# A change to a kernel

A Trainium2 kernel in raw Bass. Each change is traced through the code before it is run; then its result is given, and at the end why.

## The inputs

The reference program's inputs, by name, type and shape:

~~~text
x: float32 [12500, 64]
src: int32 [200000]
dst: int32 [200000]
edge_attr_16: float32 [200000, 16]
edge_attr_32: float32 [200000, 32]
edge_weight: float32 [200000]
L1_gnn_u: float32 [16, 1]
L1_gnn_W1: float32 [97, 128]
L1_gnn_b1: float32 [128]
L1_gnn_W2: float32 [128, 64]
L1_gnn_b2: float32 [64]
L2_gnn_W1: float32 [64, 64]
L2_gnn_b1: float32 [64]
L2_gnn_W2: float32 [64, 64]
L2_gnn_b2: float32 [64]
L3_gnn_W_node: float32 [64, 64]
L3_gnn_W_edge: float32 [16, 4]
L3_gnn_attn_src: float32 [4, 16]
L3_gnn_attn_dst: float32 [4, 16]
L3_gnn_ln_gamma: float32 [64]
L3_gnn_ln_beta: float32 [64]
~~~

## The kernel

This version passes the check below. Parts that the changes do not touch are left out, as marked.

~~~python
import concourse.bass as bass
from concourse import mybir
from contextlib import ExitStack
P = 128
N_NODES, N_EDGES, D = 12500, 200000, 64
KN = -(-N_NODES // P)
NP = KN * P
J = 16
Q = 4
NB = -(-N_EDGES // (P * 2 * J))
L = NB * 2 * J
R = 4
NBLK = 2 * NB
CHUNKS = tuple((c, min(c + P, L)) for c in range(0, L, P))
TURNS, REST = NBLK // R, NBLK % R
EP = P * L
E32, E16, HEADS, HID = 32, 16, 4, 128
HD = D // HEADS
LOW = 128
HIGH = NP // LOW
TW = D + E32 + 1
W01 = D + 2 * E32
W3 = D + HEADS
W3S = D + 2 * HEADS
HS = HD + 1
GT = 4
PARTS = ((0, 28), (28, 56), (56, 84), (84, KN))
# ... lines 28 to 33 left out
ADDED = {
    "state": 2 * NB, "stored0": 16 * NB, "stored1": 16 * NB,
# ... lines 36 to 39 left out
    "onehots": 2 * NB, "onehots_used": 2 * NB, "flag": 1, "flagrow": 1, "chain": (J - 1) * NBLK,
}
PASSES, CONVS = ("src", "c1", "c2", "at"), ("c1", "c2", "at")
ORDER = dict.fromkeys(ADDED, PASSES)
ORDER.update(dict.fromkeys((*(f"gathered{r}" for r in range(R)), "table", "table_out", "chain"),
                           CONVS))
ORDER.update(dict.fromkeys(("onehots", "onehots_used"), ("dst", "src")))
ORDER.update(dict.fromkeys(("flag", "flagrow"), ("dst", "src")))
def upto(stage, name):
    return ORDER[name].index(stage) * ADDED[name]
# ... lines 50 to 63 left out
NORM_STEPS = ("centre", "square", "var", "scale")
# ... lines 65 to 76 left out
class Steps:
# ... lines 78 to 81 left out
    def done(self, ins):
        ins.then_inc(self.sem, 1)
# ... lines 84 to 91 left out
def program(nc, a, out):
    with ExitStack() as ctx:
        def sb(name, shape, dt=f32):
            return ctx.enter_context(nc.sbuf_tensor(name, shape, dt))
        def ps(name, shape):
            return ctx.enter_context(nc.psum_tensor(name, shape, f32))
# ... lines 98 to 102 left out
        adst_at_start = dram("adst_at_start", (EP, HEADS))
# ... lines 104 to 108 left out
        table = {"c1": dram("table_c1", (NP, D)), "c2": dram("table_c2", (NP, D)),
                 "at": dram("table_at", (NP, W3))}
        adst_table = dram("adst_table", (NP, HEADS))
        bound = {(o, w): dram(f"{w}_{o}", (HIGH, LOW)) for o in ("src", "dst") for w in ("start", "end")}
        x = sb("x", [P, KN * D])
        hrows = sb("hrows", [P, KN * W3])
# ... lines 115 to 118 left out
        digits = {(o, w): sb(f"{w}_{o}", [P, L + J], bf16) for o in ("src", "dst") for w in ("hi", "lo")}
        same_dst = sb("same_dst", [P, L])
# ... lines 121 to 130 left out
        conv_rows = hrows[:, KN * HEADS:KN * HEADS + KN * D]
        before = sb("before", [P, P])
        after = sb("after", [P, P])
# ... lines 134 to 138 left out
        nstart = {o: sb(f"nstart_{o}", [P, KN]) for o in ("src", "dst")}
        nend = {o: sb(f"nend_{o}", [P, KN]) for o in ("src", "dst")}
        has = {o: sb(f"has_{o}", [P, KN]) for o in ("src", "dst")}
        end_i = {o: sb(f"end_i_{o}", [P, KN], i32) for o in ("src", "dst")}
# ... lines 143 to 146 left out
        flagrow = {o: sb(f"flagrow_{o}", [P, P]) for o in ("src", "dst")}
# ... lines 148 to 157 left out
        first_end = {o: sb(f"first_end_{o}", [P, 1]) for o in ("src", "dst")}
        fix_from = {o: sb(f"fix_from_{o}", [P, 1], i32) for o in ("src", "dst")}
        fix_to = {o: sb(f"fix_to_{o}", [P, 1], i32) for o in ("src", "dst")}
        fix_tmp = sb("fix_tmp", [P, 2])
        fix_rows = sb("fix_rows", [P, W01])
        fix_exp = sb("fix_exp", [P, 2 * HEADS])
# ... lines 164 to 174 left out
        wedge = sb("wedge", [P, J // 2 * HEADS])
# ... lines 176 to 180 left out
        first_adst = sb("first_adst", [P, HEADS])
# ... lines 182 to 186 left out
        def carve(tensor, parts, dt=f32):
            at, got = 0, {}
            for name, size in parts:
                got[name] = tensor[:, at:at + size]
                at += size
            assert at <= tensor.shape[1], at
            return got
        cut = carve(arena_b, [("onehot", 2 * J * (LOW + HIGH) // 2), *((f"rows{r}", J * TW) for r in range(R)),
# ... lines 195 to 202 left out
        hi_in = [cut[f"hi{h}"].bitcast(bf16)[0:HIGH, :] for h in range(2)]
        early = carve(arena_a, [("zeros", J * D), ("ih", Q * HIGH // 2), ("il", Q * LOW // 2),
                                ("xs0", J * D), ("xs1", J * D), ("xb0", J * D), ("xb1", J * D),
                                ("ids0", J * P), ("ids1", J * P), ("hi_t1", J * P)])
        ranking = carve(hrows, [("snap0", J * LOW), ("snap1", J * LOW), ("hi_t0", J * P)])
# ... lines 208 to 213 left out
        hi_turned = early["hi_t1"].bitcast(bf16)[:, 0:len(CHUNKS) * P]
        zeros = early["zeros"]
        xs = [early[f"xs{h}"].rearrange("p (j f) -> p j f", f=D) for h in range(2)]
        xb = [early[f"xb{h}"].rearrange("p (j f) -> p j f", f=D) for h in range(2)]
        iota_hi = early["ih"].bitcast(bf16).rearrange("p (n t) -> p n t", t=Q)
        iota_lo = early["il"].bitcast(bf16).rearrange("p (n t) -> p n t", t=Q)
        def in_groups(table):
            return table.rearrange("p (g n) t -> p g n t", g=1).to_broadcast([P, J // Q, table.shape[1], Q])
        def spread(digit, n):
            return digit.rearrange("p (g o t) -> p g o t", o=1, t=Q).to_broadcast([P, J // Q, n, Q])
        def one(onehot, k):
            return onehot[:, k // Q, :, k % Q]
        late = carve(hrows, [(f"tb{h}", J * TW) for h in range(R)])
        tb = [late[f"tb{h}"].rearrange("p (j f) -> p j f", f=TW) for h in range(R)]
# ... lines 228 to 250 stand in the diff
                S[name] = sem(name)
            return S[name]
        mrep = chunk_max_t[:, 0:W3S]
        work = carve(arena_b, [("t0", GT * P), ("t1", GT * P), ("r0", GT * P), ("r1", GT * P),
                               ("y", PK * D), ("y1", PK * D), ("s", PK * D), ("adst", KN * HEADS), ("e", PK * HEADS)])
        block = ctx.enter_context(nc.Block())
        def by_head(rows3):
            return rows3[:, :, 0:W3].rearrange("p k (c d) -> p k c d", d=HS)
        def slots(name):
            return late[name].rearrange("p (c j) -> p c j", j=J + 1)
        def rows_of(dram_ap, w):
            return dram_ap[0:EP, :].rearrange("(p l) w -> p (l w)", p=P)
        def scattered(n):
# ... lines 264 to 267 left out
        def _(sp):
            src_v = a["src"].rearrange("(p l) -> p l", p=P)
            dst_v = a["dst"].rearrange("(p l) -> p l", p=P)
# ... lines 271 to 282 left out
            sp.dma_start(rows_of(adst_at_start, HEADS).rearrange("p (n z) -> p n z", n=7),
                         bf(zeros[:, 0:L * HEADS // 7], 7)).then_inc(s("zeroed"), 16)
            for g, rows_g in states.items():
# ... lines 286 to 300 left out
            for two in range(2):
                half = slice(two * D, (two + 1) * D)
                sp.dma_start(wc["c1"][half, half], a["L2_W1"]).then_inc(wl, 16)
                sp.dma_start(wc["c2"][half, half], a["L2_W2"]).then_inc(wl, 16)
                sp.dma_start(wc["at"][half, half], a["W_node"]).then_inc(wl, 16)
                sp.dma_start(bc1[half, :], col(a["L2_b1"])).then_inc(wl, 16)
            sp.dma_start(bc2[:, :], rep(a["L2_b2"])).then_inc(wl, 16)
            sp.wait_ge(s("wedge_zero"), 1)
            for j in range(J // 2):
                sp.dma_start(wedge[j * E16:(j + 1) * E16, j * HEADS:(j + 1) * HEADS], a["W_edge"])\
# ... lines 311 to 317 left out
            for to, held in ((ids_rows, ids_turned), (hi_rows, hi_turned)):
                sp.dma_start(to[0:whole, :].rearrange("(c t) p -> t c p", t=P),
                             held[:, 0:whole].rearrange("t (c p) -> t c p", p=P)).then_inc(s("ids_out"), 16)
                sp.dma_start(to[whole:L, :], held[0:rest, whole:whole + P]).then_inc(s("ids_out"), 16)
            for n, o in enumerate(("dst", "src")):
# ... lines 323 to 340 left out
            for n in range(NBLK):
# ... lines 342 to 352 left out
            load_a32(NBLK - 1)
            for n in range(NBLK, NBLK + R):
# ... lines 355 to 363 left out
            def body(i, blocks=R, more=True):
                for h in range(blocks):
                    if more:
                        if later(i) or h >= 2:
                            sp.wait_ge(s("state"), i * R + h - 1)
# ... lines 369 to 371 left out
            def write_src(b, h):
                sp.wait_ge(s("state"), b + 1)
# ... lines 374 to 385 left out
            def write(i, h, g, w):
                sp.wait_ge(s("state"), upto(g, "state") + i * 2 + h + 1)
# ... lines 388 to 394 left out
            for g, w in (("c1", D), ("c2", D), ("at", W3S)):
                tw = W3 if g == "at" else D
                for p in range(len(PARTS)):
                    c0, c1 = columns(p)
                    sp.wait_ge(s("table"), upto(g, "table") + p + 1)
# ... lines 400 to 403 left out
                if g == "at":
                    sp.dma_start(adst_table.rearrange("(p k) w -> p (k w)", p=P), work["adst"])\
                      .then_inc(s("adst_table_out"), 16)
                    sp.wait_ge(s("adst_scattered"), 16 * KN)
                    sp.dma_start(arena_b[:, 0:L * HEADS], rows_of(adst_at_start, HEADS))\
# ... lines 409 to 412 left out
                if g == "at":
                    for n in range(3):
                        load_a16(n)
                    for n in range(NBLK):
                        write(n // 2, n % 2, g, w)
                        if n + 3 < NBLK:
# ... lines 419 to 429 left out
        def _(pool):
# ... lines 431 to 451 left out
            first_ends("dst", dst_i[:, 1:2])
            for n in range(NBLK):
# ... lines 454 to 461 left out
            def node_states(g, w, o):
                for h in range(2):
                    pool.wait_ge(s(f"stored{h}"), upto(g, f"stored{h}") + 16 * NB)
                pool.indirect_dma_start(out=fix_rows[:, 0:w], out_offset=None, in_=states[g],
                                        in_offset=AT(ap=fix_from[o][:, 0:1], axis=0)).then_inc(s("fix_in"), 16)
                pool.wait_ge(s("chunk_end"), upto(g, "chunk_end") + 1)
                pool.wait_ge(s("fixed"), upto(g, "fixed") + 1)
# ... lines 469 to 471 left out
                pool.wait_ge(s("fix_out"), upto(g, "fix_out") + 16)
# ... lines 473 to 483 left out
            for g, w in (("c1", D), ("c2", D), ("at", W3)):
                if g == "at":
                    for p in range(len(PARTS)):
                        pool.wait_ge(s("table"), upto("at", "table") + p + 1)
                        for k in range(*columns(p)):
                            pool.indirect_dma_start(out=adst_at_start, out_offset=AT(ap=start_i[:, k:k + 1], axis=0),
                                                    in_=work["adst"][:, k * HEADS:(k + 1) * HEADS], in_offset=None,
                                                    bounds_check=EP - 1, oob_is_err=False)\
                                .then_inc(s("adst_scattered"), 16)
                    pool.wait_ge(s("adst_table_out"), 16)
                    pool.indirect_dma_start(out=first_adst[:, :], out_offset=None, in_=adst_table,
                                            in_offset=AT(ap=dst_i[:, 1:2], axis=0))\
                        .then_inc(s("first_adst_in"), 16)
# ... lines 497 to 503 stand in the diff
                        pool.indirect_dma_start(out=gb[r][:, k * w:(k + 1) * w], out_offset=None, in_=table[g],
                                                in_offset=AT(ap=src_i[:, n * J + k:n * J + k + 1], axis=0))\
                            .then_inc(s(f"gathered{r}"), 16)
                node_states(g, W3S if g == "at" else D, "dst")
        roots = [0]
        def rstd(act, p):
            c0, c1 = columns(p)
            roots[0] += 1
            act.wait_ge(s("var"), roots[0])
            act.activation(stat2[:, c0:c1], stat2[:, c0:c1], ACT.Sqrt).then_inc(s("root"), 1)
        def turned_act(act, g, p, i):
            n, rows_in, q = turned_size(g, p, i), (3 * E32 if g == "mlp" else P), (FIRST[g, p] + i) % 2
            act.wait_ge(s("turned"), FIRST[g, p] + i + 1)
            to, got = work[f"t{q}"][0:rows_in, 0:n * P], bank[1 + q][0:rows_in, 0:n * P]
            if g == "c2":
                ins = act.activation(to, got, ACT.Relu, bias=bc1[:, 0:1])
            else:
                ins = act.activation(to, got, ACT.Copy)
            ins.then_inc(s("group_t"), 1)
        def hidden_act(act, p, i):
            n, at = groups(p)[i][1], FIRST_MLP["mlp", p] + i
            act.wait_ge(s("mlp_hid"), at + 1)
            act.activation(work[f"r{at % 2}"][:, 0:n * P], bank[3 + at % 2][:, 0:n * P], ACT.Relu, bias=b1[:, 0:1])\
               .then_inc(s("mlp_r"), 1)
        def dense_act(act, g, p):
            for i in range(len(groups(p))):
                turned_act(act, g, p, i)
        def attention_act(act):
            def mask_of(n):
                act.activation(msk[n % 2][:, 0:HEADS * (J + 1)].rearrange("p (c j) -> p c j", j=J + 1)[:, :, 1:J + 1],
                               bf(same_dst[:, n * J:(n + 1) * J], HEADS), ACT.Copy).then_inc(s("at_mask"), 1)
            def edges_turned(n):
                act.wait_ge(s("edges_turned"), n + 1)
# ... lines 537 to 545 stand in the diff
                        act.wait_ge(s("at_args"), n)
                    mask_of(n + 1)
# ... lines 548 to 556 stand in the diff
            act.wait_ge(s("at_fix_args"), 1)
            act.activation(fix_exp[:, :], fix_exp[:, :], ACT.Exp).then_inc(s("at_fix_exp"), 1)
        @block.scalar
        def _(act):
            for c, (t0, t1) in enumerate(CHUNKS):
                w = t1 - t0
                act.wait_ge(s("ids_spread"), 2 * c + 1)
                act.activation(ids_turned[0:w, c * P:(c + 1) * P], bank[1 + c % 3][0:w, 0:P], ACT.Copy)\
                    .then_inc(s("ids_copied"), 1)
                act.wait_ge(s("ids_spread"), 2 * c + 2)
                act.activation(hi_turned[0:w, c * P:(c + 1) * P], bank[4 + c % 3][0:w, 0:P], ACT.Copy)\
                    .then_inc(s("ids_copied"), 1)
            act.wait_ge(s("w_loaded"), 16)
            act.activation(decay[:, :], decay[:, :], ACT.Exp, scale=-1.0).then_inc(s("decay_ready"), 1)
            def snapped(n):
                act.wait_ge(s("hist_added"), n + 1)
                for q in range(J // Q):
                    ins = act.activation(snap[n % 2][:, q * Q * LOW:(q + 1) * Q * LOW], hist4[q], ACT.Copy)
                ins.then_inc(s("snap_ready"), 1)
            def hi_t_of(n):
# ... lines 577 to 580 left out
                act.activation(hi_t[n % 2], digit, ACT.Relu, bias=ones[0:HIGH, 0:1], scale=-1.0)\
# ... lines 582 to 584 left out
            for n in range(NBLK):
                if n + 1 < NBLK:
# ... lines 587 to 590 left out
                for k in range(J):
# ... lines 592 to 594 left out
                    ins = act.activation(rows[n % R][:, k, 0:D], xb[n % 2][:, k, :], ACT.Copy, scale=decay[:, t:t + 1])
                ins.then_inc(s("scaled"), 1)
# ... lines 597 to 599 left out
            for g, p in DENSE:
# ... lines 601 to 608 left out
                elif (g, p) == ("c1", len(PARTS) - 2):
# ... lines 610 to 622 left out
        def _(pe):
            for n, o in enumerate(("dst", "src")):
                if n == 0:
                    pe.wait_ge(s("consts"), 1)
                    pe.wait_ge(s("ids_ready"), 1)
                    for c, (t0, t1) in enumerate(CHUNKS):
                        if c >= 3:
                            pe.wait_ge(s("ids_copied"), 2 * (c - 3) + 2)
                        pe.matmul(bank[1 + c % 3][0:t1 - t0, 0:P], src_f[:, t0:t1], ident[:, :], start=True, stop=True,
                                  is_transpose=True).then_inc(s("ids_spread"), 1)
                        pe.matmul(bank[4 + c % 3][0:t1 - t0, 0:P], digits["src", "hi"][:, t0:t1], ident_b[:, :],
# ... lines 634 to 637 left out
                streams = 1 if o == "dst" else J
                if o == "dst":
# ... lines 640 to 643 left out
                def body(i):
                    for h in range(2):
                        pe.wait_ge(s("onehots"), upto(o, "onehots") + i * 2 + h + 1)
                        for k in range(J):
                            last = pe.matmul(hist[k % streams], one(oh_hi[h], k), one(oh_lo[h], k), start=False, stop=False)
                        last.then_inc(s("onehots_used"), 1)
                turns(pe, body)
                if o == "dst":
                    last = pe.matmul(hist[0], zero_b[:, 0:HIGH], zero_b[:, 0:LOW], start=False, stop=True)
                else:
                    for q in range(J // Q):
                        last = pe.matmul(hist4[q], zero_b[:, 0:HIGH], bf(zero_b[:, 0:LOW], Q), start=False, stop=True)
                last.then_inc(s("hist_ready"), 1)
# ... lines 657 to 659 left out
                if o == "dst":
# ... lines 661 to 664 left out
            for q in range(J // Q):
                last = pe.matmul(hist4[q], ident[0:HIGH, 0:HIGH], bases[:, q * Q * LOW:(q + 1) * Q * LOW], start=True,
                                 stop=True)
            last.then_inc(s("hist_added"), 1)
            for n in range(NBLK):
# ... lines 670 to 672 left out
                for k in range(J):
                    last = pe.matmul(hist[k], one(oh_hi[h], k), one(oh_lo[h], k), start=False, stop=True,
                                     skip_group_check=True)
                last.then_inc(s("hist_added"), 1)
                pe.wait_ge(s("hi_t_ready"), n + 1)
                for q in range(J // Q):
                    if n:
                        pe.wait_ge(s("selected"), (n - 1) * (J // Q) + q + 1)
                    for k in range(q * Q, (q + 1) * Q):
                        at = slice(k * P, (k + 1) * P)
                        last = pe.matmul(p_cnt[q][:, k % Q * P:(k % Q + 1) * P], hi_t[h][:, at], snap[h][:, at],
                                         start=True, stop=True)
                    last.then_inc(s("counted"), 1)
            def flagrow_src():
                pe.wait_ge(s("flag"), upto("src", "flag") + 1)
                pe.matmul(p_small[:, 128:256], ones[:, :], diag[:, :], start=True, stop=True)\
                  .then_inc(s("flagrow"), 1)
            def carries(g, w):
                pe.wait_ge(s("chunk_end"), upto(g, "chunk_end") + 1)
# ... lines 692 to 698 left out
                pe.wait_ge(s("carry_t"), upto(g, "carry_t") + 1)
# ... lines 700 to 708 left out
            def turn_group(g, p, i):
# ... lines 710 to 713 left out
                for t in range(n):
                    rows_in = source(g, c0 + t * (1 if g == "mlp" else 2))
                    last = pe.matmul(bank[1 + q][0:rows_in.shape[1], t * P:(t + 1) * P], rows_in, ident[:, :],
                                     start=True, stop=True, is_transpose=True)
                last.then_inc(s("turned"), 1)
            def dense(g, p):
# ... lines 720 to 722 left out
                for i in range(len(groups(p))):
# ... lines 724 to 726 left out
                    if g == "mlp":
                        m = FIRST_MLP[g, p] + i
                        pe.matmul(bank[3 + m % 2][:, 0:n * P], w1[:, :], turned, start=True, stop=True)\
# ... lines 730 to 737 left out
                    for t in range(n):
                        w_out = w.shape[1]
                        last = pe.matmul(bank[5 + at % 2][:, t * w_out:(t + 1) * w_out], turned[:, t * P:(t + 1) * P], w[:, :],
                                         start=True, stop=True)
                    last.then_inc(s("prod"), 1)
# ... lines 743 to 753 left out
            half = J // 2 * E16
            def turn_edges(n):
# ... lines 756 to 759 left out
                for m in range(2):
                    last = pe.matmul(p_turned[h][:, m * P:(m + 1) * P], a16[h][:, m * half:(m + 1) * half], ident[:, :],
                                     start=True, stop=True, is_transpose=True)
                last.then_inc(s("edges_turned"), 1)
            pe.wait_ge(s("at_begun"), 1)
            pe.wait_ge(s("wedge_in"), 16 * (J // 2))
            for n in range(NBLK):
# ... lines 767 to 770 left out
                for m in range(2):
                    last = pe.matmul(p_score[n % 2][:, m * J // 2 * HEADS:(m + 1) * J // 2 * HEADS],
                                     a16t[n % 2][:, m * P:(m + 1) * P], wedge[:, :], start=True, stop=True)
                last.then_inc(s("edges_scored"), 1)
            carries("at", W3S)
        @block.vector
        def _(v):
            chain = [0]
            def link(ins):
                chain[0] += 1
                ins.then_inc(s("v_chain"), 1)
                v.wait_ge(s("v_chain"), chain[0])
# ... lines 783 to 803 left out
            for o, ids in (("dst", dst_i[:, 1:L + 1]), ("src", src_in)):
                link(v.tensor_scalar(t_i, ids, LOW - 1, None, ALU.bitwise_and))
                link(v.tensor_copy(digits[o, "lo"][:, 0:L], t_i))
                link(v.tensor_scalar(t_i, ids, -LOW, None, ALU.bitwise_and))
                link(v.tensor_copy(digits[o, "hi"][:, 0:L], t_i))
                for w in ("hi", "lo"):
                    link(v.memset(digits[o, w][:, L:L + J], 0.0))
# ... lines 811 to 813 left out
            link(v.tensor_tensor(same_dst[:, :], dst_i[:, 1:L + 1], dst_i[:, 0:L], ALU.is_equal))
# ... lines 815 to 832 left out
            def of_dst():
                link(v.tensor_tensor(degree[:, :], nend["dst"][:, :], nstart["dst"][:, :], ALU.subtract))
                link(v.tensor_scalar(degree[:, :], degree[:, :], 1.0, None, ALU.add))
                tell("degree_ready")
                link(v.tensor_scalar(tmpk[:, :], has["dst"][:, :], -NOWHERE, NOWHERE, ALU.mult, ALU.add))
                link(v.tensor_tensor(tmpk[:, :], tmpk[:, :], nstart["dst"][:, :], ALU.add))
# ... lines 839 to 841 left out
                link(v.tensor_tensor(flag[:, :], flag[:, :], same_dst[:, 0:1], ALU.mult))
# ... lines 843 to 845 left out
                v.wait_ge(s("flagrow"), upto("dst", "flagrow") + 1)
                link(v.tensor_copy(flagrow["dst"][:, :], p_small[:, 128:256]))
            for n, o in enumerate(("dst", "src")):
                def body(i):
                    for h in range(2):
                        if later(i):
                            v.wait_ge(s("onehots_used"), upto(o, "onehots_used") + i * 2 + h - 1)
                        elif n:
                            v.wait_ge(s("onehots_used"), NB * 2)
                        at = bass.ds(blk(i, h) * J, J)
                        v.tensor_tensor(oh_hi[h], in_groups(iota_hi), spread(digits[o, "hi"][:, at], HIGH), ALU.is_equal)
                        v.tensor_tensor(oh_lo[h], in_groups(iota_lo), spread(digits[o, "lo"][:, at], LOW), ALU.is_equal)\
# ... lines 858 to 862 left out
                if o == "dst":
# ... lines 864 to 884 left out
                if o == "dst":
                    of_dst()
            def onehots_of(n):
                h, at = n % 2, slice(n * J, (n + 1) * J)
                v.tensor_tensor(oh_hi[h], in_groups(iota_hi), spread(digits["src", "hi"][:, at], HIGH), ALU.is_equal)
                v.tensor_tensor(oh_lo[h], in_groups(iota_lo), spread(digits["src", "lo"][:, at], LOW), ALU.is_equal)\
# ... lines 891 to 895 left out
            def stage_a(n, q):
                h = n % 2
                for k in range(q * Q, (q + 1) * Q):
                    t = n * J + k
                    old = xb[h][:, k - 1, :] if k else xb[1 - h][:, J - 1, :] if n else first_row[:, :]
                    if t:
                        v.wait_ge(s("v_tiles"), t)
                    v.scalar_tensor_tensor(out=xb[h][:, k, :], in0=old, scalar=same_dst[:, t:t + 1],
# ... lines 904 to 927 left out
            for n in range(NBLK + 1):
                if n < NBLK:
# ... lines 930 to 934 left out
                for q in range(J // Q):
                    if n < NBLK:
# ... lines 937 to 941 left out
                if n + 1 < NBLK:
# ... lines 943 to 945 left out
            fix_index("dst", same_dst[:, 0:1])
# ... lines 947 to 952 left out
            WS = D + E32
# ... lines 954 to 957 left out
            def caps(h, step):
                if step == 0:
# ... lines 960 to 962 left out
            for ins in same_src(0, edge_ends[:, 0:1]):
                link(ins)
            link(caps(0, 0))
            link(caps(0, 1))
            def body(i, blocks=R):
                c2.turn(i)
                for h in range(blocks):
# ... lines 970 to 973 left out
                    if later(i) or h:
                        v.wait_ge(s("state"), i * R + h)
                    for k in range(J):
                        new = st[q][:, k * W01:(k + 1) * W01]
                        if k:
                            old = st[q][:, (k - 1) * W01:k * W01]
                        elif not later(i) and h == 0:
                            old = chunk_end[:, :]
                        else:
                            old = st[1 - q][:, (J - 1) * W01:J * W01]
# ... lines 984 to 993 left out
                        xk = c2.done(v.scalar_tensor_tensor(out=new[:, 0:WS], in0=old[:, 0:WS],
# ... lines 995 to 998 left out
                        ins = v.scalar_tensor_tensor(out=new[:, WS:W01], in0=old[:, WS:W01],
                                                     scalar=cap_blk[:, q, k:k + 1],
                                                     in1=tb[h][:, k, D:WS], op0=ALU.min, op1=ALU.max)
                        if k < J - 1:
                            mk = c2.done(ins)
                        else:
                            ins.then_inc(s("state"), 1)
                assert blocks < R or c2.k == c2.per, (c2.k, c2.per)
            turns(v, body, NB * 2 // R)
            body(NB * 2 // R, 2)
            def chunk_ends(g, w):
                v.wait_ge(s("state"), upto(g, "state") + NB * 2)
# ... lines 1011 to 1019 left out
            v.wait_ge(s("flagrow"), upto("src", "flagrow") + 1)
            v.wait_ge(s("end_t"), upto("src", "end_t") + 1)
            link(v.tensor_copy(flagrow["src"][:, :], p_small[:, 128:256]))
# ... lines 1023 to 1031 left out
            v.wait_ge(s("carry"), upto("src", "carry") + 1)
# ... lines 1033 to 1053 left out
            def norm_step(step, p, y3, z3):
                c0, c1 = columns(p)
                s3 = local("s", p)
                mean, var = stat1[:, c0:c1], stat2[:, c0:c1]
                if step == "centre":
                    link(v.tensor_reduce(mean, y3, AX.X, ALU.add))
                    link(v.tensor_scalar(mean, mean, 1.0 / D, None, ALU.mult))
                elif step == "square":
                    link(v.tensor_tensor(z3, y3, bc(mean, D), ALU.subtract))
                    link(v.tensor_tensor(s3, z3, z3, ALU.mult))
                elif step == "var":
                    link(v.tensor_reduce(var, s3, AX.X, ALU.add))
# ... lines 1066 to 1072 left out
            def layer_norm(p, y3, z3):
                for step in NORM_STEPS:
                    norm_step(step, p, y3, z3)
# ... lines 1076 to 1079 left out
            link(v.tensor_tensor(tmpk[:, :], nend["src"][:, :], nstart["src"][:, :], ALU.subtract))
# ... lines 1081 to 1084 left out
            def take_group(g, p, i, to_rows):
                (c0, n), at = groups(p)[i], FIRST[g, p] + i
                v.wait_ge(s("prod"), at + 1)
                to_rows(c0, n, bank[5 + at % 2][:, 0:n * D]).then_inc(s("out_read"), 1)
# ... lines 1089 to 1105 left out
            def in_heads(c0, n, prod):
                to = hrows[:, c0 * W3:(c0 + n) * W3].rearrange("p (t c) -> p t c", c=W3)
                return v.tensor_copy(by_head(to)[:, :, :, 0:HD], prod.rearrange("p (t c d) -> p t c d", c=HEADS, d=HD))
# ... lines 1109 to 1117 left out
            def after_mlp(p, step):
                y3 = local("y1" if p % 2 else "y", p)
                if step == "centre":
                    link(v.tensor_tensor(y3, y3, part(x, p), ALU.add))
                norm_step(step, p, y3, part(x, p))
                if step == "scale":
                    tell("rows_made")
            def beside_takes(steps, g, p, to_rows):
                for i in range(max(len(steps), len(groups(p)))):
                    if i < len(steps):
                        do, p_of, step = steps[i]
                        do(p_of, step)
# ... lines 1130 to 1132 left out
            def before_mlp(p, step):
                norm_step(step, p, part(x, p), part(x, p))
            last = len(PARTS) - 1
            from_src(0)
            for p in range(len(PARTS)):
                steps = [(after_mlp, p - 1, step) for step in NORM_STEPS if p]
                steps += [(before_mlp, p, step) for step in NORM_STEPS]
                beside_takes(steps, "mlp", p, add_bias(p))
                if p < last:
                    from_src(p + 1)
                    if p:
                        take("c1", p - 1, by_dinv)
                        tell("table")
                else:
                    beside_takes([(after_mlp, p, step) for step in NORM_STEPS], "c1", p - 1, by_dinv)
# ... lines 1148 to 1201 stand in the diff
                for n in range(NBLK):
                    h, r = n % 2, n % R
                    if n >= 2:
                        v.wait_ge(s(f"stored{h}"), upto(g, f"stored{h}") + 16 * (n // 2))
                    if n:
                        v.wait_ge(s("state"), upto(g, "state") + n)
                    v.wait_ge(s(f"gathered{r}"), upto(g, f"gathered{r}") + (n // R + 1) * (16 * J))
                    for k in range(J):
                        if k:
                            old = st[h][:, (k - 1) * D:k * D]
                            v.wait_ge(s("chain"), chained)
                        elif n == 0:
                            old = chunk_end[:, 0:D]
                        else:
                            old = st[1 - h][:, (J - 1) * D:J * D]
                        e = n * J + k
                        ins = v.scalar_tensor_tensor(out=st[h][:, k * D:(k + 1) * D], in0=old,
                                                     scalar=same_dst[:, e:e + 1],
                                                     in1=gb[r][:, k * D:(k + 1) * D], op0=ALU.mult, op1=ALU.add)
                        if k < J - 1:
                            ins.then_inc(s("chain"), 1)
                            chained += 1
                        else:
                            ins.then_inc(s("state"), 1)
                assert chained == upto(g, "chain") + ADDED["chain"]
                chunk_ends(g, D)
                tell("chunk_end")
                v.wait_ge(s("end_t"), upto(g, "end_t") + 1)
                link(v.tensor_tensor_scan(chunk_in_t[0:D, 1:P + 1], flagrow["dst"][0:D, :], p_small[0:D, 0:P], 0.0,
                                          ALU.mult, ALU.add))
                tell("carry_t")
                v.wait_ge(s("carry"), upto(g, "carry") + 1)
                link(v.tensor_copy(chunk_in[:, 0:D], p_small[:, 384:384 + D]))
                v.wait_ge(s("fix_in"), upto(g, "fix_in") + 16)
                link(v.tensor_tensor(fix_rows[:, 0:D], fix_rows[:, 0:D], chunk_in[:, 0:D], ALU.add))
                tell("fixed")
            def conv_nodes(g, p):
                nodes_in(g, p)
# ... lines 1240 to 1251 stand in the diff
                conv_nodes("c1", p)
                tell("rows_made")
                take("c2", p, by_dinv)
                tell("table")
            conv("c2")
            v.wait_ge(s("table_out"), upto("at", "table_out"))
            for p in range(len(PARTS)):
                conv_nodes("c2", p)
                xp, rows3 = part(x, p), part(conv_rows, p)
                link(v.tensor_tensor(rows3, rows3, every(bc2, p), ALU.add))
                link(v.scalar_tensor_tensor(out=xp, in0=rows3, scalar=0.0, in1=xp, op0=ALU.max, op1=ALU.add))
                layer_norm(p, xp, xp)
                tell("rows_made")
                take("at", p, in_heads)
                rows3 = part(hrows, p, W3)
                pr = local("s", p)
                pr4 = pr.rearrange("p k (c d) -> p k c d", d=HD)
                for wv, to in ((asrc_w, by_head(rows3)[:, :, :, HD]), (adst_w, part(work["adst"], p, HEADS))):
                    wv_all = wv[:, :].rearrange("p (o c d) -> p o c d", o=1, c=HEADS).to_broadcast(pr4.shape)
                    link(v.tensor_tensor(pr4, by_head(rows3)[:, :, :, 0:HD], wv_all, ALU.mult))
                    link(v.tensor_reduce(to, pr4, AX.X, ALU.add))
                tell("table")
            v.wait_ge(s("adst_in"), 16)
            v.wait_ge(s("first_adst_in"), 16)
            adst = arena_b[:, 0:L * HEADS]
            adst_h = adst.rearrange("p (l c) -> p c l", c=HEADS)
            for hd in range(HEADS):
                link(v.tensor_tensor_scan(adst_h[:, hd, :], same_dst[:, :], adst_h[:, hd, :],
                                          first_adst[:, hd:hd + 1], ALU.mult, ALU.add))
            link(v.memset(late["mx"], 0.0))
            for h in range(2):
# ... lines 1283 to 1309 stand in the diff
                    v.wait_ge(s("at_mask"), n + 1)
                    v.tensor_tensor_scan(late["fw"], msk[h][:, 0:slot_count], late["lk"], 0.0, ALU.mult, ALU.max)\
                        .then_inc(s("score"), 1)
                elif step == 5:
                    v.wait_ge(s("score"), n * 5 + 4)
                    v.tensor_tensor_scan(late["mx"][:, ::-1], msk[h][:, 1:slot_count + 1][:, ::-1],
                                         late["fw"][:, ::-1], 0.0, ALU.mult, ALU.max).then_inc(s("score"), 1)
                elif step == 6:
                    v.wait_ge(s("score"), n * 5 + 5)
# ... lines 1319 to 1346 stand in the diff
            tell("chunk_end")
            v.wait_ge(s("end_t"), upto("at", "end_t") + 2)
            fr = flagrow["dst"][0:W3S, :]
            pm, psum_t = p_small[0:W3S, 256:384], p_small[0:W3S, 0:P]
            mo = chunk_max_t[0:W3S, :]
            t1, t2 = chunk_t1[0:W3S, :], chunk_t2[0:W3S, :]
            link(v.memset(chunk_max_t[:, 0:1], 0.0))
            link(v.tensor_tensor_scan(mo[:, 1:P + 1], fr, pm, 0.0, ALU.mult, ALU.max))
            link(v.tensor_tensor(t1, fr, mo[:, 0:P], ALU.mult))
            link(v.tensor_tensor(t1, t1, mo[:, 1:P + 1], ALU.subtract))
            link(v.tensor_tensor(t2, pm, mo[:, 1:P + 1], ALU.subtract))
            tell("at_chunk_args")
            v.wait_ge(s("at_chunk_exp"), 2)
# ... lines 1360 to 1363 left out
            v.wait_ge(s("carry"), upto("at", "carry") + 2)
            link(v.tensor_copy(chunk_in[:, 0:W3], p_small[:, 384:384 + W3]))
            link(v.tensor_copy(chunk_in[:, W3:W3S], p_small[:, W3:W3S]))
            v.wait_ge(s("fix_in"), upto("at", "fix_in") + 16)
            e_state, e_carry = fix_exp[:, 0:HEADS], fix_exp[:, HEADS:2 * HEADS]
            link(v.tensor_tensor(chunk_end[:, 0:HEADS], fix_rows[:, W3:W3S], chunk_in[:, W3:W3S], ALU.max))
            link(v.tensor_tensor(e_state, fix_rows[:, W3:W3S], chunk_end[:, 0:HEADS], ALU.subtract))
            link(v.tensor_tensor(e_carry, chunk_in[:, W3:W3S], chunk_end[:, 0:HEADS], ALU.subtract))
            tell("at_fix_args")
            v.wait_ge(s("at_fix_exp"), 1)
            for t, e in ((fix_rows, e_state), (chunk_in, e_carry)):
                sums = t[:, 0:W3].rearrange("p (c d) -> p c d", d=HS)
                link(v.tensor_tensor(sums, sums, bc(e, HS), ALU.mult))
            link(v.tensor_tensor(fix_rows[:, 0:W3], fix_rows[:, 0:W3], chunk_in[:, 0:W3], ALU.add))
            tell("fixed")
            for p in range(len(PARTS)):
                nodes_in("at", p)
                got, y, xp = gathered(W3S, p), local("y", p), part(x, p)
                inv = local("e", p, HEADS)
                link(v.tensor_scalar(inv, by_head(got)[:, :, :, HD], 1e-8, None, ALU.add))
                link(v.reciprocal(inv, inv))
                sums = by_head(got)[:, :, :, 0:HD]
                inv4 = inv.rearrange("p k (c o) -> p k c o", o=1).to_broadcast(sums.shape)
                link(v.tensor_tensor(sums, sums, inv4, ALU.mult))
                link(v.tensor_tensor(y.rearrange("p k (c d) -> p k c d", d=HD), sums,
                                     by_head(part(hrows, p, W3))[:, :, :, 0:HD], ALU.add))
# ... lines 1390 to 1395 left out
_NAMES = {
    "x": "x", "src": "src", "dst": "dst", "a16": "edge_attr_16", "a32": "edge_attr_32", "w": "edge_weight",
# ... lines 1398 to 1402 left out
def kernel(**inputs):
# ... lines 1404 to 1408 left out
    for short, name in _NAMES.items():
        v = np.asarray(inputs[name])
        rows_padded = {"x": NP, "src": EP, "dst": EP, "a16": EP, "a32": EP, "w": EP}.get(short)
        if rows_padded:
            full = np.full((rows_padded,) + v.shape[1:], N_NODES if short in ("src", "dst") else 0, v.dtype)
# ... lines 1414 to 1422 left out
~~~

## The check

Each version is built for the chip and then run in the instruction-level simulator with its race detector on. The run must end, and the outputs must be finite and agree with the reference within bounds. A version can fail by a data race, a semaphore race, a deadlock, NaN or inf, wrong values, a read of memory that it has not written, or a refusal by the build. The simulator fills memory that was never written with NaN and refuses most reads of bytes that still belong to an earlier tile. The race detector takes semaphore waits and drains, with what follows from them, as order. Queue order serves between TensorE's matmuls and transposes, except in the row-tile case below; on another engine it does not order a compute instruction's write after an earlier compute instruction's read, whatever the distance. It also counts as data races, when nothing orders them, two engines on one PSUM bank and 32-partition quadrant, reads included; two matmuls from different row tiles of one tiling mode into one bank and quadrant; and two Pool instructions in which different Q7 cores both read or both write the same 16 partitions, the cores being counted from each operand's start partition. A wait on an engine's compute instruction covers its earlier compute instructions. Most reads of SBUF or PSUM bytes last written under another tensor's name are refused, padding included.

## Change 1, to the kernel above

~~~diff
--- before.py
+++ after.py
@@ -228,23 +228,23 @@
         late = carve(arena_a, [("st0", J * W01), ("st1", J * W01), *((f"g{r}", J * W3) for r in range(R)),
                                ("a16_0", J * E16), ("a16_1", J * E16), ("a16t0", J * E16), ("a16t1", J * E16),
                                ("sc0", J * HEADS), ("sc1", J * HEADS), ("lk", HEADS * (J + 1)),
-                               ("fw", HEADS * (J + 1)), ("mx", HEADS * (J + 1)), ("df", HEADS * (J + 1)),
-                               ("ex", HEADS * (J + 1)), ("msk0", HEADS * (J + 1) + 1),
-                               ("msk1", HEADS * (J + 1) + 1), ("tmp", W3)])
+                               ("fw", HEADS * (J + 1)), ("df", HEADS * (J + 1)), ("tmp", W3)])
         st = [late[f"st{h}"] for h in range(2)]
         gb = [late[f"g{r}"] for r in range(R)]
-        msk = [late[f"msk{h}"] for h in range(2)]
-        run = {2 ** level: digits[o, w][:, :].bitcast(f32)[:, 0:NBLK * J // 2].rearrange("p (n k) -> p n k", k=J // 2)
-               for level, (o, w) in ((1, ("dst", "hi")), (2, ("dst", "lo")), (3, ("src", "hi")))}
         a16 = [late[f"a16_{h}"] for h in range(2)]
         a16t = [late[f"a16t{h}"] for h in range(2)]
-        bank = [ps(f"bank{n}", [P, 512]) for n in range(8)]
+        banks = ps("banks", [P, 8 * 512])
+        bank = [banks[:, n * 512:(n + 1) * 512] for n in range(8)]
         hist4 = [bank[q][0:HIGH, :] for q in range(J // Q)]
         hist = [hist4[k // Q][:, k % Q * LOW:(k % Q + 1) * LOW] for k in range(J)]
         p_cnt = [bank[J // Q + q] for q in range(J // Q)]
         p_small = bank[7]
         p_turned = [bank[1 + h][:, 0:J * E16] for h in range(2)]
-        p_score = [bank[3 + h][:, 0:J * HEADS] for h in range(2)]
+        p_score = [bank[3][:, h * 256:h * 256 + J * HEADS] for h in range(2)]
+        weighed_rows = banks[:, 4 * 512:4 * 512 + J * W3].rearrange("p (j w) -> p j w", w=W3)
+        late |= carve(bank[0], [("scp0", J * HEADS), ("scp1", J * HEADS), ("sl", J * HEADS), ("mx", HEADS * (J + 1)),
+                                ("ex", HEADS * (J + 1)), ("msk0", HEADS * (J + 1) + 1), ("msk1", HEADS * (J + 1) + 1)])
+        msk = [late[f"msk{h}"] for h in range(2)]
         S = {}
         def s(name):
             if name not in S:
@@ -497,7 +497,9 @@
                 pool.wait_ge(s("table_out"), upto(g, "table_out") + 16 * len(PARTS))
                 pool.wait_ge(s("src_held"), 16)
                 for n in range(NBLK):
-                    if n >= R:
+                    if n >= R and g == "at":
+                        pool.wait_ge(s("weighed"), n - R + 1)
+                    elif n >= R:
                         pool.wait_ge(s("state"), upto(g, "state") + n - R + 1)
                     r = n % R
                     for k in range(J):
@@ -537,9 +539,13 @@
                 if n >= 2:
                     act.wait_ge(s("edges_scored"), n - 1)
                 act.activation(a16t[n % 2], p_turned[n % 2], ACT.Copy).then_inc(s("edges_t"), 1)
+            def score_scaled(n):
+                act.wait_ge(s("score"), n * 5 + 2)
+                act.activation(late["sl"], late[f"sc{n % 2}"], ACT.Copy, scale=0.2).then_inc(s("scores_scaled"), 1)
             act.wait_ge(s("at_begun"), 1)
             mask_of(0)
             edges_turned(0)
+            score_scaled(0)
             for n in range(NBLK):
                 if n + 1 < NBLK:
                     if n:
@@ -548,9 +554,8 @@
                     edges_turned(n + 1)
                 act.wait_ge(s("at_args"), n + 1)
                 act.activation(late["ex"], late["df"], ACT.Exp).then_inc(s("at_exp"), 1)
-                g3 = gb[n % R].rearrange("p (j w) -> p j w", w=W3)
-                act.activation(by_head(g3)[:, :, :, HD], slots("df")[:, :, 1:J + 1].rearrange("p c j -> p j c"),
-                               ACT.Exp).then_inc(s("at_exp"), 1)
+                if n + 1 < NBLK:
+                    score_scaled(n + 1)
             act.wait_ge(s("at_chunk_args"), 1)
             act.activation(chunk_t1[0:W3S, :], chunk_t1[0:W3S, :], ACT.Exp).then_inc(s("at_chunk_exp"), 1)
             act.activation(chunk_t2[0:W3S, :], chunk_t2[0:W3S, :], ACT.Exp).then_inc(s("at_chunk_exp"), 1)
@@ -1148,54 +1153,6 @@
                     tell("table")
             take("c1", last, by_dinv)
             tell("table")
-            halves_joined = {"first": 0, "second": 0}
-            def sums_of(n, raw, carried, made, scored=None):
-                e, half = n * J, J // 2
-                def join(k, old, scalar, first):
-                    return v.scalar_tensor_tensor(out=made[:, k, :], in0=old, scalar=scalar, in1=raw[:, k, :] if first else made[:, k, :],
-                                                  op0=ALU.mult, op1=ALU.add)
-                def joined(which, ins):
-                    halves_joined[which] += 1
-                    ins.then_inc(s(f"joined_{which}"), 1)
-                def after_half(which):
-                    v.wait_ge(s(f"joined_{which}"), halves_joined[which])
-                def pairs(ks):
-                    for k in ks:
-                        last = join(k, raw[:, k - 1, :], same_dst[:, e + k:e + k + 1], True)
-                    return last
-                def level(span, ks):
-                    for k in ks:
-                        if k // span % 2:
-                            last = join(k, made[:, k // span * span - 1, :],
-                                        run[span][:, n, k // (2 * span) * span + k % span:][:, 0:1], k % span == 0)
-                    return last
-                def score(step):
-                    if scored:
-                        score_step(scored, step)
-                first, second = range(half), range(half, J)
-                joined("first", join(0, carried, same_dst[:, e:e + 1], True))
-                joined("second", pairs(range(half + 1, J, 2)))
-                pairs(range(3, half, 2))
-                score(1)
-                after_half("first")
-                joined("first", join(1, made[:, 0, :], same_dst[:, e + 1:e + 2], True))
-                after_half("second")
-                joined("second", level(2, second))
-                score(2)
-                after_half("first")
-                joined("first", level(2, first))
-                after_half("second")
-                joined("second", level(4, second))
-                score(3)
-                after_half("first")
-                joined("first", level(4, first))
-                score(4)
-                after_half("second")
-                after_half("first")
-                level(half, range(half, half + 4))
-                score(5)
-                level(half, range(half + 4, J)).then_inc(s("state"), 1)
-                score(6)
             def conv(g):
                 link(v.memset(chunk_end[:, :], 0.0))
                 chained = upto(g, "chain")
@@ -1240,12 +1197,6 @@
                 rows3 = part(conv_rows, p)
                 link(v.tensor_tensor(rows3, gathered(D, p), rows3, ALU.add))
                 link(v.tensor_tensor(rows3, rows3, per_node(dinv, p, D), ALU.mult))
-            for span, product in run.items():
-                uppers = same_dst[:, :].rearrange("p (m two k) -> p m two k", two=2, k=span)[:, :, 1, :]
-                to = product.rearrange("p n (m k) -> p (n m) k", k=span)
-                link(v.tensor_copy(to, uppers))
-                for k in range(1, span):
-                    link(v.tensor_tensor(to[:, :, k], to[:, :, k], to[:, :, k - 1], ALU.mult))
             conv("c1")
             v.wait_ge(s("table_out"), upto("c2", "table_out"))
             for p in range(len(PARTS)):
@@ -1283,27 +1234,27 @@
                 link(v.memset(msk[h], 0.0))
             tell("at_begun")
             link(v.memset(chunk_end[:, :], 0.0))
-            lk, mx, df = slots("lk"), slots("mx"), slots("df")
-            of_edges = [slots(w)[:, :, 1:J + 1].rearrange("p c j -> p j c") for w in ("lk", "mx", "ex")]
-            lk_e, mx_e, ex_e = of_edges
+            lk, mx = slots("lk"), slots("mx")
+            lk_e, mx_e, ex_e = [slots(w)[:, :, 1:J + 1].rearrange("p c j -> p j c") for w in ("lk", "mx", "ex")]
             slot_count = HEADS * (J + 1)
             def score_step(n, step):
                 h, r = n % 2, n % R
-                sc3 = late[f"sc{h}"].rearrange("p (j c) -> p j c", c=HEADS)
+                sc, scp = late[f"sc{h}"], late[f"scp{h}"]
+                sc3, scp3 = sc.rearrange("p (j c) -> p j c", c=HEADS), scp.rearrange("p (j c) -> p j c", c=HEADS)
                 g3 = gb[r].rearrange("p (j w) -> p j w", w=W3)
                 if step == 0:
                     v.wait_ge(s("edges_scored"), n + 1)
-                    v.tensor_tensor(late[f"sc{h}"], p_score[h], adst[:, n * J * HEADS:(n + 1) * J * HEADS], ALU.add)\
+                    v.tensor_tensor(scp, p_score[h], adst[:, n * J * HEADS:(n + 1) * J * HEADS], ALU.add)\
                         .then_inc(s("scores_read"), 1)
                 elif step == 1:
                     v.tensor_copy(lk[:, :, 0:1], mx[:, :, J:J + 1]).then_inc(s("score"), 1)
                 elif step == 2:
                     v.wait_ge(s("scores_read"), n + 1)
                     v.wait_ge(s(f"gathered{r}"), upto("at", f"gathered{r}") + (n // R + 1) * (16 * J))
-                    v.tensor_tensor(sc3, sc3, by_head(g3)[:, :, :, HD], ALU.add).then_inc(s("score"), 1)
+                    v.tensor_tensor(sc3, scp3, by_head(g3)[:, :, :, HD], ALU.add).then_inc(s("score"), 1)
                 elif step == 3:
-                    v.wait_ge(s("score"), n * 5 + 2)
-                    v.scalar_tensor_tensor(out=lk_e, in0=sc3, scalar=0.2, in1=sc3, op0=ALU.mult, op1=ALU.max)\
+                    v.wait_ge(s("scores_scaled"), n + 1)
+                    v.tensor_tensor(lk_e, sc3, late["sl"].rearrange("p (j c) -> p j c", c=HEADS), ALU.max)\
                         .then_inc(s("score"), 1)
                 elif step == 4:
                     v.wait_ge(s("score"), n * 5 + 3)
@@ -1319,28 +1270,43 @@
                     v.tensor_tensor(late["df"], late["lk"], late["mx"], ALU.subtract).then_inc(s("at_args"), 1)
             for step in range(7):
                 score_step(0, step)
+            chained = upto("at", "chain")
             for n in range(NBLK):
-                h, r = n % 2, n % R
+                h, r, e = n % 2, n % R, n * J
                 g3 = gb[r].rearrange("p (j w) -> p j w", w=W3)
                 s3 = st[h][:, 0:J * W3S].rearrange("p (j w) -> p j w", w=W3S)
                 ahead = n + 1 < NBLK
                 if n >= 2:
                     v.wait_ge(s(f"stored{h}"), upto("at", f"stored{h}") + 16 * (n // 2))
                 v.tensor_copy(s3[:, :, W3:W3S], mx_e)
-                v.wait_ge(s("at_exp"), n * 2 + 2)
+                v.wait_ge(s("at_exp"), n + 1)
                 carried = chunk_end[:, 0:W3] if n == 0 else st[1 - h][:, (J - 1) * W3S:(J - 1) * W3S + W3]
                 if n:
                     v.wait_ge(s("state"), upto("at", "state") + n)
                 v.tensor_tensor(late["tmp"].rearrange("p (c d) -> p c d", d=HS),
                                 carried.rearrange("p (c d) -> p c d", d=HS),
                                 slots("ex")[:, :, 0:1].to_broadcast([P, HEADS, HS]), ALU.mult)
-                hview = by_head(g3)[:, :, :, 0:HD]
-                v.tensor_tensor(hview, hview, ex_e.rearrange("p j (c o) -> p j c o", o=1)
+                v.tensor_copy(by_head(weighed_rows)[:, :, :, HD], ex_e)
+                v.tensor_tensor(by_head(weighed_rows)[:, :, :, 0:HD], by_head(g3)[:, :, :, 0:HD],
+                                ex_e.rearrange("p j (c o) -> p j c o", o=1)
                                 .to_broadcast([P, J, HEADS, HD]), ALU.mult).then_inc(s("weighed"), 1)
                 if ahead:
                     score_step(n + 1, 0)
                 v.wait_ge(s("weighed"), n + 1)
-                sums_of(n, g3, late["tmp"], s3[:, :, 0:W3], n + 1 if ahead else None)
+                for k in range(J):
+                    if k:
+                        v.wait_ge(s("chain"), chained)
+                    ins = v.scalar_tensor_tensor(out=s3[:, k, 0:W3], in0=s3[:, k - 1, 0:W3] if k else late["tmp"],
+                                                 scalar=same_dst[:, e + k:e + k + 1], in1=weighed_rows[:, k, :],
+                                                 op0=ALU.mult, op1=ALU.add)
+                    if k < J - 1:
+                        ins.then_inc(s("chain"), 1)
+                        chained += 1
+                    else:
+                        ins.then_inc(s("state"), 1)
+                    if ahead and k % 2 and k < 12:
+                        score_step(n + 1, k // 2 + 1)
+            assert chained == upto("at", "chain") + ADDED["chain"]
             chunk_ends("at", W3S)
             link(v.tensor_copy(mrep[:, 0:W3].rearrange("p (c d) -> p c d", d=HS), bc(chunk_end[:, W3:W3S], HS)))
             link(v.tensor_copy(mrep[:, W3:W3S], chunk_end[:, W3:W3S]))
~~~

### Trace

1. The hunks, in the diff's order.
   - Carve of `arena_a`: `mx`, `ex`, `msk0` and `msk1` leave, and `run` (a view of `digits`) is deleted.
   - PSUM becomes one tensor `banks` of [128, 4096], with `bank[n]` as its slices. Both halves of `p_score` now lie in bank 3. `weighed_rows` starts at bank 4. `scp0`, `scp1`, `sl`, `mx`, `ex`, `msk0` and `msk1` lie in bank 0.
   - Pool: for "at", slot reuse waits on `weighed` instead of `state`.
   - ACT: new `score_scaled(n)` writes `sl` and increments `scores_scaled`. The second Exp is gone, so `at_exp` counts one per block.
   - DVE: `sums_of` and the `run` products are removed.
   - `score_step` reads and writes the new places, and step 3 waits on `scores_scaled`.
   - The block loop copies `ex_e` into `weighed_rows`, multiplies into it, and runs a 16-link chain on `chain`.

2. Space. `banks` is 4096 × 4 = 16 KiB per partition, exactly the PSUM. Bank 0's carve is 64+64+64+68+68+69+69 = 466 columns, within 512. `weighed_rows` is 16·68 = 1088 columns, 2048 to 3135, so it covers banks 4 and 5 and the first 64 columns of bank 6. `p_small` in bank 7 is clear of it. SBUF shrinks.

3. Are the new operands legal? The Trainium skill's PSUM page allows a VectorE instruction at most one tensor input from PSUM.
   - Step 0 reads `p_score` (PSUM) and `adst` (SBUF).
   - Step 2 reads `scp3` and `g3`.
   - Step 3 reads `sc3` (SBUF) and `sl` (PSUM).
   - Steps 4 and 5 read `msk` with `lk` or `fw`.
   - Step 6 reads `lk` and `mx`.
   - The weighing reads `g3` and `ex_e`, and each link reads SBUF `s3` or `tmp` with `weighed_rows`.

   Each has one PSUM tensor input. All PSUM writes are fp32, and no Pool instruction touches these. Legal.

4. Does every read have a writer? `mx` is cleared by `link(v.memset(late["mx"], 0.0))` and the masks by `link(v.memset(msk[h], 0.0))` before `at_begun`. `sl` and `ex` are fully written by ACT before DVE waits on `scores_scaled` and `at_exp`. In `weighed_rows`, the copy fills column HD of each head and the multiply fills 0:HD, so all 68 columns are written. `wait_ge(s("weighed"), n + 1)` covers the earlier copy and `tmp` on the same engine.

5. Do the counts add up? `chain` gets 15 increments per block, matching `(J - 1) * NBLK`, and "at" is in `CONVS`. `state` gets one per block. `score` gets five per block (steps 1 to 5). For `k` = 1, 3, 5, 7, 9, 11 the steps run as 1 to 6. `at_exp` is one per block and is waited at n+1. Pool at n=4 waits `weighed` ≥ 1, which follows block 0's last reads of `gb[0]`. These agree.

6. Is there a deadlock in the new ACT wait? `score_scaled(0)` waits for `score` ≥ 2. That needs step 0 of block 0, hence `edges_scored` 1, hence `edges_t` 1, which `edges_turned(0)` gives before it. `score_scaled(n+1)` comes after ACT's Exp of block n and after `edges_turned(n+1)`, so DVE can pass `at_exp` and `edges_scored`. Some PE waits are left out, but no cycle shows in the printed lines.

7. Bank 3: can PE write `p_score` for block m while DVE reads block m-1? A separate bank guarded this before. The PE's own lines 767 to 770 are left out. On ACT, `score_scaled(m-1)` waits `score` ≥ (m-1)·5+2, which is step 2 of block m-1. That step follows step 0's `scores_read`. Only later on ACT comes `edges_turned(m)`, which produces the `a16t` that this matmul multiplies. Given the wait that this data needs, the write follows the read, and that suspicion closes for m=1 as well as for later blocks.

8. Bank 0 now has two engines. ACT writes `msk`, `sl` and `ex`; DVE reads all three, and reads and writes `mx` and `scp`. The PSUM page says two engines on the same bank and 32-partition quadrant collide even at disjoint columns, reads included. Each pair therefore needs an order. All these operands span 128 partitions.

9. First trip on ACT: `mask_of(0)`, `edges_turned(0)`, `score_scaled(0)`. Then loop n=0 holds `if n + 1 < NBLK:` with `if n:` false, so `mask_of(1)` is issued with no wait at all. It writes `msk1` in bank 0 after `score_scaled(0)` in ACT's queue.
   DVE at that time: step 3 of block 0 does `v.wait_ge(s("scores_scaled"), n + 1)` with value 1, then reads `late["sl"]` in bank 0. `scores_scaled` reaches 1 at the completion of `score_scaled(0)`, so both `mask_of(1)` and step 3 are free from that moment. Does anything order them? Step 3 does not wait for `at_mask` 2, and `mask_of(1)` does not wait for `score` 3. Step 4 waits for `at_mask` ≥ 1, already given by `mask_of(0)`. Step 4 then reads `msk0`, and step 5 reads `msk0` and writes `mx`, all in bank 0 and all unordered with `mask_of(1)`. ACT's next wait that covers those DVE steps is `at_args` ≥ 1, after `mask_of(1)`.

10. Middle trip, n=5: ACT's `wait_ge(at_args, 5)` covers DVE's steps only up to step 6 of block 4. The preceding `score_scaled(5)` waited `score` ≥ 27, step 2 of block 5. `mask_of(6)` then writes bank 0 while DVE performs steps 3 to 6 of block 5, whose waits are `scores_scaled` 6, `score` 28, `at_mask` 6, `score` 29 and 30. None of them names `mask_of(6)`. The pair is open again on every such block. On the last trip n+1 = NBLK, so no mask is written.

11. Other bank 0 pairs. Exp into `ex` for block n starts at `at_args` n+1. DVE then issues `v.tensor_copy(s3[:, :, W3:W3S], mx_e)`, which reads bank 0, before its wait on `at_exp`. That is a second unordered pair. `score_scaled(n+1)` waits for step 2, and DVE's next bank 0 access, step 3, waits for it, so that pair closes. Banks 4 to 6 see only DVE in this phase.

12. Weighing: operands, counts, coverage and space close. The bank 0 placement leaves ACT's `mask_of(n+1)` unordered with DVE's steps 3 to 5 of block n, from block 0 on, and every line that decides it is printed. The Exp against the `mx_e` copy is the next such pair. Neither depends on timing for a detector that takes only waits and drains, with what follows from them, as order between these two engines. The forecast is a PSUM bank conflict reported as a data race.

Verdict before the run: it fails with a data race (chance of passing: 3 in 100).

### Result

The version failed with a data race.

~~~text
PsumBankConflict: PSUM bank conflict (core 0): DVE READ(banks) and the earlier Activation WRITE(banks) both use PSUM bank 0, partitions 0-31, and nothing orders them: the earlier instruction is Activation instruction #2325 and engine DVE is only synchronized with Activation instructions through #2324.
Prior Instruction I-25911 : ACT Activation out=[dt.float32@banks_set+398:[[4096, 128], [17, 4], [1, 16]]] in=[dt.float32@same_dst_set+16:[[1568, 128], [0, 4], [1, 16]], 0, 1, 0] func=ActivationFunctionType.Copy  update:S[at_mask]++1
Current Instruction I-49174 : DVE TensorTensor wait:S[scores_scaled]>=1 out=[dt.float32@arena_a_set+9601:[[12544, 128], [1, 16], [17, 4]]] in=[dt.float32@arena_a_set+9472:[[12544, 128], [1, 64]], dt.float32@banks_set+128:[[4096, 128], [1, 64]]] op=AluOpType.max  update:S[score]++1
~~~

## Trying a fix

Steps 9 and 10 found this: Activation #2325, I-25911, is `mask_of(1)` writing `banks` at +398, `msk1`; DVE's I-49174, step 3, reads `sl` at +128 knowing only #2324, `score_scaled(0)`. Step 11 found its twin, the `mx_e` copy. ACT and DVE must alternate on bank 0.

~~~diff
--- before.py
+++ after.py
@@ -549,9 +549,8 @@
             for n in range(NBLK):
                 if n + 1 < NBLK:
-                    if n:
-                        act.wait_ge(s("at_args"), n)
-                    mask_of(n + 1)
                     edges_turned(n + 1)
                 act.wait_ge(s("at_args"), n + 1)
+                if n + 1 < NBLK:
+                    mask_of(n + 1)
                 act.activation(late["ex"], late["df"], ACT.Exp).then_inc(s("at_exp"), 1)
                 if n + 1 < NBLK:
@@ -1279,6 +1278,6 @@
                 if n >= 2:
                     v.wait_ge(s(f"stored{h}"), upto("at", f"stored{h}") + 16 * (n // 2))
+                v.wait_ge(s("at_exp"), n + 1)
                 v.tensor_copy(s3[:, :, W3:W3S], mx_e)
-                v.wait_ge(s("at_exp"), n + 1)
                 carried = chunk_end[:, 0:W3] if n == 0 else st[1 - h][:, (J - 1) * W3S:(J - 1) * W3S + W3]
                 if n:
~~~

`mask_of(n + 1)` now follows `at_args` n+1, after DVE's steps 3 to 6 of block n, and precedes the Exp whose `at_exp` admits DVE's next bank 0 access, the `mx_e` copy. `score_scaled(n + 1)` stays fenced by `score` and `scores_scaled`. Counts and space are unchanged. The removed `at_args` wait is repeated by the preceding trip, and no cycle appears. What remains is left-out PE and SP lines that could hide a second fault. Chance of passing: 88 in 100.

The patched version passed the check.

The pass confirms that ordering the two engines on bank 0 cures the reported fault; no PE line had to change. It was not run on a chip. ACT gives up writing `mask_of(n + 1)` beside steps 3 to 6 of block n, and DVE gives up the `mx_e` copy beside the Exp. All placements of the change stay. The first hunk was not run without the second, so the run does not prove the need of the second; that need rests on the printed lines.

## Why change 1 failed

The rule is from the Trainium skill's PSUM page and the stated check: two engines on one PSUM bank and quadrant need an order, even at disjoint columns. Before the change, masks and scores lay in `arena_a`, which is SBUF, where the bank rule does not apply and the bytes differ.

A chip would be exposed too: the page measured `PSUM_COLLISION`, status 1004 and wrong reads for such pairs when they overlap. This kernel on a chip: not run.

The trace in hindsight. The forecast before the run was right, and step 9 decided it by naming the pair that the message reports. The counts that hold are 466 columns in bank 0, `weighed_rows` at 2048 to 3135, and `score` 27 to 30 in block 5.

Step 2 is wrong that SBUF shrinks. The carve of `arena_a` gets shorter, but no hunk changes an SBUF allocation, and the message shows a row of `arena_a` as 12544 elements.

Steps 6 and 7 rested in part on left-out PE lines. The failing run stopped too early to settle them; the patched version passes with those lines and both `p_score` halves in bank 3 unchanged.

Step 11's second pair, the Exp writing `ex` against the `mx_e` copy, follows from the printed lines. No run reported it, and the patched version orders it by `at_exp`.

To carry over. When scratch buffers move from SBUF into one PSUM bank, list every TensorE, ScalarE and VectorE access to that bank. For each pair on two engines that share a 32-partition quadrant, find the waits that order it, directly or through other instructions, at disjoint columns too. Look first at look-ahead writes such as `mask_of(n + 1)`, whose old waits protected only their own bytes.
